# A change to a kernel

A Trainium2 kernel in raw Bass. Each change is traced through the code before it is run; then its result is given, and at the end why.

## The inputs

The reference program's inputs, by name, type and shape:

~~~text
L0_attn_x: float32 [4, 2048, 256]
L0_attn_rkv_w: float32 [1536, 256]
L0_attn_out_w: float32 [256, 512]
L0_attn_time_decay: float32 [256]
L0_attn_time_first: float32 [256]
L0_attn_time_decay_rev: float32 [256]
L0_attn_time_first_rev: float32 [256]
L0_ffn_gate_w: float32 [32, 256]
L0_ffn_gate_b: float32 [32]
L0_ffn_w1: float32 [32, 257, 1024]
L0_ffn_w2: float32 [32, 1025, 256]
L1_attn_wq: float32 [256, 256]
L1_attn_wk: float32 [256, 256]
L1_attn_wv: float32 [256, 256]
L1_ffn_router_prob: float32 [4, 512, 4]
L1_ffn_norm_w: float32 [256]
L1_ffn_norm_b: float32 [256]
L1_ffn_q_w: float32 [256, 256]
L1_ffn_q_b: float32 [256]
L1_ffn_k_w: float32 [256, 256]
L1_ffn_k_b: float32 [256]
L1_ffn_v_w: float32 [256, 256]
L1_ffn_v_b: float32 [256]
L1_ffn_o_w: float32 [256, 256]
L1_ffn_o_b: float32 [256]
~~~

## The kernel

This version passes the check below. Parts that the changes do not touch are left out, as marked.

~~~python
from contextlib import ExitStack
import concourse.bass as bass
from concourse import mybir
F32 = mybir.dt.float32
F32R = mybir.dt.float32r
ALU = mybir.AluOpType
ACT = mybir.ActivationFunctionType
AX_X = mybir.AxisListType.X
P = 128
B, T, D = 4, 2048, 256
TOK = B * T
GT = 512
J = GT // P
# ... lines 14 to 16 left out
def wait(eng, sem, value, step=None):
    if isinstance(value, int):
        if value > 0:
            eng.wait_ge(sem, value)
        return
    eng.wait_ge(sem, value)
    if step is not None:
        eng.sem_inc(step, 1)
# ... lines 25 to 37 left out
    def __init__(self, eng, sem, per_round, step=None):
        self.eng, self.sem, self.per, self.step = eng, sem, per_round, step
# ... lines 40 to 48 left out
    def link(self, ins, apart=False):
# ... lines 50 to 60 left out
    def sb(self, name, shape, dt=F32):
        return self.ctx.enter_context(self.nc.sbuf_tensor(f"{self.tag}_{name}", shape, dt))
    def ps(self, name, shape, dt=F32):
        return self.ctx.enter_context(self.nc.psum_tensor(f"{self.tag}_{name}", shape, dt))
    def sem(self, name):
        self.sems.append(self.nc.alloc_semaphore(name=f"{self.tag}_{name}"))
        return self.sems[-1]
def group(v, g):
    if isinstance(g, int):
        return v[g]
    n = len(v.shape)
    axes = " ".join("abcdef"[:n - 1])
    return v[bass.ds(g, 1)].rearrange(f"o {axes} -> (o a) {' '.join('abcdef'[1:n - 1])}")
def tokens(ap):
    return ap.rearrange("(g j p) n -> g p j n", j=J, p=P)
# ... lines 76 to 80 left out
        ins = nc.vector.bn_stats(stats[:, j, :], src[:, j, :])
    ch.link(ins, apart=True)
    for j in range(J):
        ins = nc.vector.bn_aggr(mv[:, j, :], stats[:, j, :])
# ... lines 85 to 88 left out
def ln_apply(nc, src, mv, rstd, dst):
    for j in range(J):
        ins = nc.vector.tensor_scalar(dst[:, j, :], src[:, j, :], mv[:, j, 0:1], rstd[:, j:j + 1],
                                      ALU.subtract, ALU.mult)
    return ins
def phase_norm_x(nc, x_v, ident_d, xnT_d):
    NX = 4
    with ExitStack() as ctx:
        m = Mem(nc, ctx, "nx")
        X = [m.sb(f"X{u}", [P, J, D]) for u in range(NX)]
# ... lines 99 to 103 left out
        RS = [m.sb(f"RS{u}", [P, J]) for u in range(2)]
# ... lines 105 to 108 left out
        const_ld, half_set, stat, var, eps, rs, xn_done, turned, xt = (m.sem(n) for n in (
            "const_ld", "half_set", "stat", "var", "eps", "rs", "xn_done", "turned", "xt"))
# ... lines 111 to 113 left out
        def _(sp):
            for g in range(NG):
                wait(sp, xn_done, g - NX + 1)
                sp.dma_start(X[g % NX][:, :, :], group(x_v, g)).then_inc(x_ld[g % NX], 16)
# ... lines 118 to 120 left out
        def _(pool):
            nc.gpsimd.memset(nhalf[:, :], -0.5).then_inc(half_set, 1)
            pool.wait_ge(half_set, 1)
            for g in range(NG):
                wait(pool, var, g + 1)
                nc.gpsimd.tensor_scalar(VE[g % 2][:, :], MV[g % 2][:, :, 1], EPS, None, ALU.add).then_inc(eps, 1)
                wait(pool, eps, g + 1)
                wait(pool, xn_done, g - 1)
                nc.gpsimd.tensor_tensor(RS[g % 2][:, :], VE[g % 2][:, :], nhalf[:, :], ALU.pow).then_inc(rs, 1)
# ... lines 130 to 142 left out
        def _(act):
            for g in range(NG):
# ... lines 145 to 149 left out
                act.dma_start(group(out_v, g), XT[u][:, :, :]).then_inc(t_st[u], 16)
# ... lines 151 to 153 left out
        def _(dve):
            def stats(g):
                wait(dve, x_ld[g % NX], 16 * (g // NX + 1))
                for j in range(J):
                    ins = nc.vector.bn_stats(ST[g % 2][:, j, :], X[g % NX][:, j, :])
                ins.then_inc(stat, 1)
                wait(dve, stat, g + 1)
                for j in range(J):
                    ins = nc.vector.bn_aggr(MV[g % 2][:, j, :], ST[g % 2][:, j, :])
                ins.then_inc(var, 1)
            def normed(g):
                wait(dve, rs, g + 1)
                wait(dve, turned, g - 1)
                for j in range(J):
                    ins = nc.vector.tensor_scalar(XN[g % 2][:, j, :], X[g % NX][:, j, :], MV[g % 2][:, j, 0:1],
                                                  RS[g % 2][:, j:j + 1], ALU.subtract, ALU.mult)
# ... lines 170 to 196 left out
def phase_attention(nc, tag, H, DH, scale, qk_d, v_d, out_d, ident_d, units=None):
# ... lines 198 to 269 left out
    with ExitStack() as ctx:
# ... lines 271 to 347 left out
        def _(sp):
# ... lines 349 to 360 left out
            def load(it, s):
# ... lines 362 to 364 left out
                for h in HALVES:
                    for k, part in enumerate((0, 0, 1)):
                        if it > 0:
                            sp.dma_start(QT[u][h + k * DH:h + (k + 1) * DH, :].bitcast(F32),
                                         group(qk_d[0, part], it)).then_inc(loaded[u], 16)
                    for k, part in enumerate((0, 1, 0)):
                        sp.dma_start(KT[u][h + k * DH:h + (k + 1) * DH, :].bitcast(F32),
                                     group(qk_d[1, part], it)).then_inc(loaded[u], 16)
                sp.dma_start(VS[u][:, :, :], group(v_d, it)).then_inc(loaded[u], 16)
# ... lines 374 to 380 left out
            def store(it, s):
                wait(sp, norm_done, it + 1, sp_step)
                if TWO:
                    sp.dma_start(out_d[it // H][:, :, it % H * DH:(it % H + 1) * DH], O[s % 2][:, :, :]).then_inc(ostored[s % 2], 16)
                    return
                for c, (bh, e) in enumerate(units[it]):
                    sp.dma_start(out_d[bh][:, e * W:(e + 1) * W],
                                 O[s % 2][c * DH:(c + 1) * DH, :]).then_inc(ostored[s % 2], 16)
# ... lines 389 to 405 left out
            def window(n, s):
# ... lines 407 to 410 left out
                if not isinstance(n, int) or n > 0:
                    store(n - 1, s + NBUF - 1)
# ... lines 413 to 415 left out
            store(N - 1, N - 1)
# ... lines 417 to 419 left out
        def _(pool):
# ... lines 421 to 432 left out
            def normalise_turned(it, s):
# ... lines 434 to 437 left out
                nc.gpsimd.tensor_tensor(out, fo[:, :, :, 0:DH],
                                        REC[s % 2][:, :, :].to_broadcast([P, W // P, NCH, DH]),
                                        ALU.mult).then_inc(norm_done, 1)
# ... lines 441 to 572 left out
        def _(act):
            if TWO:
                for h in HALVES:
                    for k, part in enumerate((0, 0, 1)):
                        act.dma_start(QT[0][h + k * DH:h + (k + 1) * DH, :].bitcast(F32),
                                      group(qk_d[0, part], 0)).then_inc(loaded[0], 16)
# ... lines 579 to 581 left out
            def exps(it, s, t):
# ... lines 583 to 588 left out
                nc.scalar.activation(PB[:, t % NPB, :], SP_[r][:, :],
                                     ACT.Exp, scale=scale).then_inc(exp_done, 1)
# ... lines 591 to 603 left out
            def put_sums(it):
# ... lines 605 to 608 left out
                nc.scalar.activation(L[:, :], LS[:, :], ACT.Exp, scale=-1.0).then_inc(rec_done, 1)
# ... lines 610 to 631 left out
        def _(dve):
# ... lines 633 to 649 left out
            def normalise(it, s):
# ... lines 651 to 653 left out
                nc.vector.tensor_tensor(O[s % 2][:, :], L[:, :], AVS[s % 2][:, :],
                                        ALU.mult).then_inc(norm_done, 1)
# ... lines 656 to 680 left out
def phase_wkv(nc, xnT_d, wT_d, decay_d, first_d, ident_d, ycat_d):
# ... lines 682 to 687 left out
    with ExitStack() as ctx:
# ... lines 689 to 703 left out
        pv, carry, num_done, den_done, d_done, n2_done, er_min, ln_r, ln_d, s_done, n_put, g_done, y_done = (
            m.sem(n) for n in ("pv", "carry", "num_done", "den_done", "d_done", "n2_done", "er_min", "ln_r", "ln_d",
                               "s_done", "n_put", "g_done", "y_done"))
# ... lines 707 to 724 left out
        def _(sp):
# ... lines 726 to 731 left out
            def store(b, n):
                dr, h, c = UNITS[n]
                wait(sp, y_done, NU * b + n + 1)
                sp.dma_start(y_v[b][dr * CC + h, :, span(dr, c):span(dr, c) + TC],
                             Y[n % 2][:, :]).then_inc(stored[n % 2], 16)
            load(0)
            for b in range(B):
                for n in range(NU):
# ... lines 740 to 742 left out
                    store(b, n)
# ... lines 744 to 746 left out
        def _(pe):
# ... lines 748 to 763 left out
            def numerator(b, n):
                g, s = NU * b + n, n % 2
                wait(pe, y_done, g)
# ... lines 767 to 781 left out
        def _(act):
# ... lines 783 to 786 left out
            def weights(b, n):
# ... lines 788 to 794 left out
                nc.scalar.activation(timed(ER[s][:, :], dr), PQ[2][:, :], ACT.Exp, scale=-1.0).then_inc(r_got, 1)
                wait(act, dd, g + 1)
                nc.scalar.activation(E1S[s][:, :], DL[s][:, :], ACT.Relu).then_inc(relu, 1)
                nc.scalar.activation(E2S[s][:, :], DL[s][:, :], ACT.Relu, scale=-1.0).then_inc(relu, 1)
                nc.scalar.activation(RHO[s][:, :], DL[s][:, :], ACT.Relu, bias=cz[:, j:j + 1],
                                     scale=-1.0).then_inc(relu, 1)
                wait(act, relu, 3 * g + 1)
                nc.scalar.activation(E1S[s][:, :], E1S[s][:, :], ACT.Exp, scale=-1.0).then_inc(ex, 1)
                wait(act, relu, 3 * g + 2)
                nc.scalar.activation(E2S[s][:, :], E2S[s][:, :], ACT.Exp, scale=-1.0).then_inc(ex, 1)
                wait(act, relu, 3 * g + 3)
                nc.scalar.activation(RHO[s][:, :], RHO[s][:, :], ACT.Exp, bias=cap[:, 0:1],
                                     scale=-1.0).then_inc(ex, 1)
            def gain(b, n):
                g, s = NU * b + n, n % 2
                wait(act, er_min, g + 1)
                nc.scalar.activation(ER[s][:, :], ER[s][:, :], ACT.Ln, bias=one[:, 0:1]).then_inc(ln_r, 1)
                wait(act, d_done, g + 1)
                nc.scalar.activation(PD[s][:, :], PD[s][:, :], ACT.Ln).then_inc(ln_d, 1)
                wait(act, y_done, g - 1)
                wait(act, s_done, g + 1)
                nc.scalar.activation(G[s][:, :], PD[s][:, :], ACT.Exp, scale=-1.0).then_inc(g_done, 1)
# ... lines 817 to 823 left out
        def _(pool):
            for g in range(B * NU):
# ... lines 826 to 830 left out
                nc.gpsimd.tensor_tensor(EV[s][:, :], E2S[s][:, :], V[s][:, :], ALU.mult).then_inc(pv, 1)
# ... lines 832 to 834 left out
                nc.gpsimd.tensor_tensor(T2[s][:, :], RHO[s][:, :], V[s][:, :], ALU.mult).then_inc(pv, 1)
        @block.vector
        def _(dve):
            dve.wait_ge(const_ld, 64)
            dve.wait_ge(w_exp, 1)
            nc.vector.tensor_scalar(w[:, :], w[:, :], -1.0, None, ALU.mult).then_inc(w_ready, 1)
            dve.wait_ge(w_ready, 1)
            nc.vector.scalar_tensor_tensor(out=cz[:, :], in0=w[:, :], scalar=-1.0, in1=u_[:, :], op0=ALU.mult,
# ... lines 843 to 857 left out
            def alpha(b, n):
# ... lines 859 to 863 left out
                nc.vector.tensor_tensor_scan(MN[s][:, 1:TC + 1], w[:, j:j + 1].to_broadcast([P, TC]),
# ... lines 865 to 873 left out
            def sums(b, n):
# ... lines 875 to 877 left out
                nc.vector.tensor_tensor_scan(DEN[s][:, 1:TC + 1], E1S[s][:, :], E2S[s][:, :], DEN[s][:, 0:1],
                                             ALU.mult, ALU.add).then_inc(den_done, 1)
# ... lines 880 to 884 left out
                nc.vector.tensor_tensor_scan(NUM[s][:, 1:TC + 1], E1S[s][:, :], EV[s][:, :], NUM[s][:, 0:1],
                                             ALU.mult, ALU.add).then_inc(num_done, 1)
# ... lines 887 to 899 left out
            def result(b, n):
                dr, h, c = UNITS[n]
                s, g = n % 2, NU * b + n
                wait(dve, n_put, g + 1)
                wait(dve, n2_done, g + 1)
                wait(dve, g_done, g + 1)
                wait(dve, stored[s], 8 * NU * b + 16 * (n // 2))
                nc.vector.tensor_tensor(timed(Y[s][:, :], dr), NP[:, :], G[s][:, :], ALU.mult).then_inc(y_done, 1)
            for b in range(B):
                for n in range(NU):
                    alpha(b, n)
                    if back(b, n, 2):
                        result(*back(b, n, 2))
# ... lines 913 to 918 left out
            result(B - 1, NU - 2)
# ... lines 920 to 922 left out
            result(*last)
# ... lines 924 to 926 left out
def phase_gate(nc, y_d, ow_d, x_d, xnew_d, rows, lg, ident_d, gw_d, gb_d):
    E4 = T // GT
    NGR = B * E4
    NX, NC = 3, 2 * CC
    tag = "r2"
    with ExitStack() as ctx:
        m = Mem(nc, ctx, tag)
        A = [m.sb(f"A{u}", [P, NC, GT]) for u in range(2)]
        X = [m.sb(f"X{u}", [P, J, D]) for u in range(NX)]
        XT = [m.sb(f"XT{u}", [P, CC, GT]) for u in range(2)]
        OW, OC = (m.sb(q, [P, NC, D]) for q in ("OW", "OC"))
# ... lines 938 to 944 left out
        GB = m.sb("GB", [B * EXPERTS, 1])
        PA = [m.ps(f"PA{u}", [P, J, D]) for u in range(2)]
        PT = m.ps("PT", [P, CC, GT])
        PG = m.ps("PG", [B * EXPERTS, GT])
        const_ld, ow_ld, half_set, o_stat, o_var, o_cent, a_done, stat0, stat1, var0, var1, eps0, eps1, rs0, rs1 = (
            m.sem(n) for n in ("const_ld", "ow_ld", "half_set", "o_stat", "o_var", "o_cent", "a_done", "stat0",
# ... lines 951 to 959 left out
        def _(sp):
            def load_a(g):
                wait(sp, a_done, g - 1)
                sp.dma_start(A[g % 2][:, :, :], group(y_d.rearrange("q p (g t) -> g p q t", t=GT), g))\
                    .then_inc(a_ld[g % 2], 16)
            def load_x(g):
# ... lines 966 to 968 left out
                sp.dma_start(X[u][:, :, :], group(tokens(x_d), g)).then_inc(x_ld[u], 16)
            def store(g):
                wait(sp, x_sum, g + 1)
                sp.dma_start(group(held(xnew_d), g), X[g % NX][:, :, :]).then_inc(x_st[g % NX], 16)
            sp.dma_start(OW[:, :, :], ow_d.rearrange("(q p) n -> p q n", p=P)).then_inc(ow_ld, 16)
# ... lines 974 to 981 left out
            for g in range(NGR):
# ... lines 983 to 985 left out
                store(g)
# ... lines 987 to 989 left out
        def _(pool):
            nc.gpsimd.memset(nhalf[:, :], -0.5).then_inc(half_set, 1)
            pool.wait_ge(half_set, 1)
# ... lines 993 to 1008 left out
        def _(pe):
            def source(g):
# ... lines 1011 to 1013 left out
                for j in range(J):
                    for q in range(NC):
                        ins = nc.tensor.matmul(PA[u][:, j, :], A[u][:, q, j * P:(j + 1) * P], OC[:, q, :],
                                               start=(q == 0), stop=(q == NC - 1))
                ins.then_inc(a_done, 1)
# ... lines 1019 to 1047 left out
        def _(act):
# ... lines 1049 to 1056 left out
            def take_logits(g):
                es = experts_of(g)
                wait(act, gated, g + 1)
                nc.scalar.activation(lg[es, g % E4 * GT:(g % E4 + 1) * GT], PG[es, :], ACT.Identity,
                                     bias=GB[es, 0:1]).then_inc(logits, 1)
# ... lines 1062 to 1068 left out
        def _(dve):
            def stats_a(g):
                wait(dve, a_done, g + 1)
                for j in range(J):
                    ins = nc.vector.bn_stats(ST0[:, j, :], PA[g % 2][:, j, :])
# ... lines 1074 to 1078 left out
            def add(g):
# ... lines 1080 to 1082 left out
                for j in range(J):
                    ins = nc.vector.scalar_tensor_tensor(out=X[u][:, j, :], in0=PA[g % 2][:, j, :],
                                                         scalar=RS0[:, j:j + 1], in1=X[u][:, j, :],
                                                         op0=ALU.mult, op1=ALU.add)
                ins.then_inc(x_sum, 1)
            def stats_x(g):
                wait(dve, x_sum, g + 1)
                for j in range(J):
                    ins = nc.vector.bn_stats(ST1[:, j, :], X[g % NX][:, j, :])
# ... lines 1092 to 1096 left out
            def normed(g):
                wait(dve, rs1, g + 1)
                for j in range(J):
                    ins = nc.vector.tensor_scalar(rows[:, g, j, :], X[g % NX][:, j, :], MV1[:, j, 0:1],
                                                  RS1[:, j:j + 1], ALU.subtract, ALU.mult)
                ins.then_inc(xn_done, 1)
            dve.wait_ge(ow_ld, 16)
            for q in range(NC):
                ins = nc.vector.bn_stats(OST[:, q, :], OW[:, q, :])
# ... lines 1106 to 1111 left out
            for q in range(NC):
                ins = nc.vector.tensor_scalar(OC[:, q, :], OW[:, q, :], OMV[:, q, 0:1], None, ALU.subtract)
# ... lines 1114 to 1121 left out
def phase_sliced(nc, ao_d, x_d, xnew_d, scales, ident_d, w_d, bias_d, nw_d, nb_d, qk_d, v_d):
    E4 = T // GT
    NGR = B * E4
    H, DH = HEADS2, DH2
    NX = 3
    tag = "r6"
    with ExitStack() as ctx:
        m = Mem(nc, ctx, tag)
        A = [m.sb(f"A{u}", [P, J, D]) for u in range(NX)]
        X = [m.sb(f"X{u}", [P, J, D]) for u in range(NX)]
# ... lines 1132 to 1141 left out
        NW, NB = (m.sb(q, [P, CC]) for q in ("NW", "NB"))
# ... lines 1143 to 1145 left out
        BCE = m.sb("BCE", [P, E4, 2 * CC])
# ... lines 1147 to 1153 left out
        const_ld, half_set, stat0, stat1, var0, var1, eps0, eps1, rs0, rs1 = (m.sem(n) for n in (
            "const_ld", "half_set", "stat0", "stat1", "var0", "var1", "eps0", "eps1", "rs0", "rs1"))
# ... lines 1156 to 1169 left out
        def _(sp):
            def load(g):
# ... lines 1172 to 1177 left out
                sp.dma_start(X[u][:, :, :], group(held(x_d), g)).then_inc(x_ld[u], 16)
            def store(g):
                u = g % 2
                wait(sp, xs_done, g + 1)
                sp.dma_start(group(held(xnew_d), g), XS[u][:, :, :]).then_inc(xs_st[u], 16)
            def store_qkv(g):
# ... lines 1184 to 1186 left out
                for a in range(2):
                    cs, k = (CC, P) if a else (len(rows(e)), rows(e)[0])
                    wait(sp, lo_done, so_far(g, CC * a + cs - 1))
                    for part, tile in enumerate((HI, LO)):
                        out = qk[a, part].rearrange("(c p) t -> p c t", p=P)
                        sp.dma_start(out[0:k, 0:cs, e * GT:(e + 1) * GT],
                                     tile[u][0:k, CC * a:CC * a + cs, :].bitcast(F32)).then_inc(l_st[u], 16)
# ... lines 1194 to 1199 left out
            with nc.allow_non_contiguous_dma(reason="columns of features"):
                sp.dma_start(BC[:, :], bias_d[0:2].rearrange("a (c p) -> p (a c)", p=P)).then_inc(const_ld, 16)
                sp.dma_start(NW[:, :], nw_d.rearrange("(c p) -> p c", p=P)).then_inc(const_ld, 16)
                sp.dma_start(NB[:, :], nb_d.rearrange("(c p) -> p c", p=P)).then_inc(const_ld, 16)
            sp.dma_start(BV[:, :], bias_d[2].partition_broadcast(P)).then_inc(const_ld, 16)
            load(1)
            for g in range(NGR):
                if g + 2 < NGR:
                    load(g + 2)
                store(g)
# ... lines 1210 to 1216 left out
        def _(pool):
            nc.gpsimd.memset(nhalf[:, :, :], -0.5).then_inc(half_set, 1)
            pool.wait_ge(half_set, 1)
# ... lines 1220 to 1224 left out
            def scale1(g):
                wait(pool, var1, g + 1)
                nc.gpsimd.tensor_scalar(VE1[:, 0, :], MV1[:, :, 1], 1.0 + EPS, EPS * EPS, ALU.mult,
# ... lines 1228 to 1237 left out
        def _(pe):
            pe.wait_ge(const_ld, 16 * 6)
            pe.wait_ge(nb_wide, CC)
            for e in range(E4):
                ks = rows(e)
                for q in range(2 * CC):
                    for c, k in enumerate(ks):
                        nc.tensor.matmul(PO[0][:, 0, e * 2 * CC + q:e * 2 * CC + q + 1],
                                         WQ[0:k, c, q * P:(q + 1) * P], NB[0:k, c:c + 1],
# ... lines 1247 to 1284 left out
        def _(act):
            def shifted(g):
# ... lines 1287 to 1290 left out
                for j in range(J):
                    ins = nc.scalar.activation(XS[u][:, j, :], X[g % NX][:, j, :], ACT.Identity,
                                               bias=NB0[u][:, j:j + 1])
# ... lines 1294 to 1298 left out
            def high(g):
                e, u = g % E4, g % 2
                wait(act, l_st[u], 80 * (g // 2))
                for a in range(2):
                    wait(act, proj, 2 * g + a + 1)
                    for c in range(CC if a else len(rows(e))):
                        q = a * CC + c
                        nc.scalar.activation(HI[u][:, q, :], PO[a][:, c, :], ACT.Identity,
                                             bias=BCE[:, e, q:q + 1]).then_inc(hi_done, 1)
# ... lines 1308 to 1313 left out
        def _(dve):
# ... lines 1315 to 1323 left out
            def add(g):
# ... lines 1325 to 1327 left out
                for j in range(J):
                    ins = nc.vector.scalar_tensor_tensor(out=X[u][:, j, :], in0=A[u][:, j, :], scalar=RS0[:, j:j + 1],
                                                         in1=X[u][:, j, :], op0=ALU.mult, op1=ALU.add)
                ins.then_inc(x_sum, 1)
                wait(dve, xs_done, g - 1)
                nc.vector.scalar_tensor_tensor(out=NB0[g % 2][:, :], in0=MV0[:, :, 0], scalar=-1.0, in1=RS0[:, :],
                                               op0=ALU.mult, op1=ALU.mult).then_inc(nb0_done, 1)
            def stats_x(g):
                wait(dve, x_sum, g + 1)
                for j in range(J):
                    ins = nc.vector.bn_stats(ST1[:, j, :], X[g % NX][:, j, :])
# ... lines 1339 to 1343 left out
            def inner(g):
# ... lines 1345 to 1347 left out
                for j in range(J):
                    ins = nc.vector.tensor_scalar(XI[u][:, j, :], X[g % NX][:, j, :], MV1[:, j, 0:1],
                                                  scales[:, g, 0, j:j + 1], ALU.subtract, ALU.mult)
# ... lines 1351 to 1360 left out
            def values(g):
                e, u = g % E4, g % 2
                wait(dve, vproj, g + 1)
                bv = BVE[:, e, :].rearrange("p (h d) -> p h d", d=DH).unsqueeze(2).to_broadcast([P, H, J, DH])
# ... lines 1365 to 1368 left out
            for c in range(CC):
                nc.vector.tensor_copy(NBB[:, c, :], NB[:, c:c + 1].to_broadcast([P, P])).then_inc(nb_wide, 1)
            for c in range(CC):
                nc.vector.tensor_scalar(WS[:, c, :], WQ[:, c, :], NW[:, c:c + 1], None, ALU.mult).then_inc(w_scaled, 1)
            for g in range(NGR):
# ... lines 1374 to 1378 left out
                if g == 0:
                    dve.wait_ge(b_put, 1)
                    nc.vector.tensor_tensor(BCE[:, :, :],
                                            PO[0][:, 0, 0:E4 * 2 * CC].rearrange("p (e q) -> p e q", q=2 * CC),
                                            BC[:, :].unsqueeze(1).to_broadcast([P, E4, 2 * CC]),
                                            ALU.add).then_inc(b_done, 1)
                    nc.vector.tensor_tensor(BVE[:, :, :], PV[:, :, :],
                                            BV[:, :].unsqueeze(1).to_broadcast([P, E4, D]), ALU.add).then_inc(b_done, 1)
# ... lines 1387 to 1392 left out
def phase_rope(nc, routed_d, eo_d, x_d, xnew_d, ident_d, w_d, rope_d, qk_d, v_d):
    E4 = T // GT
    NGR = B * E4
    H, DH = HEADS1, DH1
    VW = 32
    NX = 3
    NBK = T // P
    tag = "r4"
    with ExitStack() as ctx:
        m = Mem(nc, ctx, tag)
        A = [m.sb(f"A{u}", [EXPERTS, GT]) for u in range(NX)]
        X = [m.sb(f"X{u}", [P, J, D]) for u in range(NX)]
        XT = [m.sb(f"XT{u}", [P, CC, GT]) for u in range(2)]
        O, OC = (m.sb(q, [EXPERTS, B, D]) for q in ("O", "OC"))
# ... lines 1407 to 1424 left out
        PA = m.ps("PA", [P, J, D])
# ... lines 1426 to 1429 left out
        const_ld, w_ld, o_ld, half_set, mean_set, vb_set, o_stat, o_var, o_cent, w_mean, w_cent, tables = (
            m.sem(n) for n in ("const_ld", "w_ld", "o_ld", "half_set", "mean_set", "vb_set", "o_stat", "o_var",
                               "o_cent", "w_mean", "w_cent", "tables"))
        a_done, stat0, stat1, var0, var1, eps0, eps1, rs0, rs1, x_sum, turned, xt, half_turned = (m.sem(n) for n in (
            "a_done", "stat0", "stat1", "var0", "var1", "eps0", "eps1", "rs0", "rs1", "x_sum", "turned", "xt",
# ... lines 1435 to 1441 left out
        def _(sp):
            def load(g):
                b, e = divmod(g, E4)
                u = g % NX
                wait(sp, a_done, g - NX + 1)
# ... lines 1447 to 1450 left out
                sp.dma_start(X[u][:, :, :], group(held(x_d), g)).then_inc(x_ld[u], 16)
            def store(g):
                wait(sp, x_sum, g + 1)
                sp.dma_start(group(held(xnew_d), g), X[g % NX][:, :, :]).then_inc(x_st[g % NX], 16)
# ... lines 1455 to 1473 left out
            for g in range(NGR):
                if g + 2 < NGR:
                    load(g + 2)
                store(g)
# ... lines 1478 to 1486 left out
        def _(pool):
            nc.gpsimd.memset(nhalf[:, :], -0.5).then_inc(half_set, 1)
# ... lines 1489 to 1496 left out
            pool.wait_ge(half_set, 1)
# ... lines 1498 to 1534 left out
        def _(pe):
            def source(g):
# ... lines 1537 to 1539 left out
                for j in range(J):
                    ins = nc.tensor.matmul(PA[:, j, :], A[u][:, j * P:(j + 1) * P], OC[:, g // E4, :],
                                           start=True, stop=True)
                ins.then_inc(a_done, 1)
            def turn(g):
                wait(pe, x_sum, g + 1)
                for c in range(CC):
                    wait(pe, xt, CC * (g - 1) + c + 1)
                    for j in range(J):
                        ins = nc.tensor.transpose(PT[:, c, j * P:(j + 1) * P],
                                                  X[g % NX][:, j, c * P:(c + 1) * P], ident[:, :])
# ... lines 1551 to 1606 left out
        def _(act):
# ... lines 1608 to 1619 left out
            def values(g, q):
# ... lines 1621 to 1624 left out
                for jj in range(2):
                    j = 2 * q + jj
                    ins = nc.scalar.activation(VB[u][:, :, j, 0:DH], PV[:, jj, :].rearrange("p (h d) -> p h d", d=DH),
                                               ACT.Identity, scale=RS1[u][:, j:j + 1])
# ... lines 1629 to 1643 left out
        def _(dve):
            def stats_a(g):
                wait(dve, a_done, g + 1)
                for j in range(J):
                    ins = nc.vector.bn_stats(ST0[:, j, :], PA[:, j, :])
# ... lines 1649 to 1653 left out
            def add(g):
# ... lines 1655 to 1657 left out
                for j in range(J):
                    ins = nc.vector.scalar_tensor_tensor(out=X[u][:, j, :], in0=PA[:, j, :], scalar=RS0[:, j:j + 1],
                                                         in1=X[u][:, j, :], op0=ALU.mult, op1=ALU.add)
                ins.then_inc(x_sum, 1)
            def stats_x(g):
                wait(dve, x_sum, g + 1)
                for j in range(J):
                    ins = nc.vector.bn_stats(ST1[:, j, :], X[g % NX][:, j, :])
# ... lines 1666 to 1670 left out
            def rope(g, j):
# ... lines 1672 to 1674 left out
                cos, sin = (t[:, blk, :, :].unsqueeze(1).to_broadcast([P, 2 * H, DH // 2, 2]) for t in (COS, SIN))
                wait(dve, proj, n + 1)
                wait(dve, rs1, g + 1)
                nc.vector.scalar_tensor_tensor(out=ts, in0=qk[:, :, :, ::-1], scalar=RS1[u][:, j:j + 1], in1=sin,
                                               op0=ALU.mult, op1=ALU.mult).then_inc(crossed, 1)
                wait(dve, crossed, n + 1)
                nc.vector.scalar_tensor_tensor(out=qk, in0=qk, scalar=RS1[u][:, j:j + 1], in1=cos,
                                               op0=ALU.mult, op1=ALU.mult).then_inc(direct, 1)
# ... lines 1683 to 1708 left out
            for r in range(2):
                nc.vector.tensor_copy(COS[:, :, :, r], ROPE[:, :, 0, 1, :]).then_inc(tables, 1)
                nc.vector.tensor_scalar(SIN[:, :, :, r], ROPE[:, :, 1, 1, :], 2.0 * r - 1.0, None,
                                        ALU.mult).then_inc(tables, 1)
# ... lines 1713 to 1723 left out
def phase_experts(nc, rows, LG, w1_d, w2_d, pick_d, ident_d, w_d, o_d):
    HID = 1024
    NB, HC = T // P, HID // P
# ... lines 1727 to 1730 left out
    with ExitStack() as ctx:
# ... lines 1732 to 1735 left out
        WTS = m.sb("WTS", [P, NB, BE])
# ... lines 1737 to 1761 left out
        merged, ms_done, ms_turned, mts_done, me_done, pk_done, h_put, h_got, t_put, t_got, o_put, o_got, o_st = (
            m.sem(n) for n in ("merged", "ms_done", "ms_turned", "mts_done", "me_done", "pk_done", "h_put", "h_got",
                               "t_put", "t_got", "o_put", "o_got", "o_st"))
# ... lines 1765 to 1769 left out
        def _(sp):
# ... lines 1771 to 1793 left out
            for k in range(4):
                sp.dma_start(o_d.rearrange("b (g k) d -> k b g d", k=4)[k],
                             OS[32 * k:32 * k + B, :, :]).then_inc(o_st, 16)
            sp.wait_ge(w_st, 16)
            sp.wait_ge(o_st, 64)
# ... lines 1799 to 1807 left out
        def _(dve):
# ... lines 1809 to 1812 left out
            nc.vector.tensor_scalar(LG[:, :], LG[:, :], rtotal[:, 0:1], None, ALU.mult).then_inc(soft, 1)
# ... lines 1814 to 1819 left out
            for n in range(NB // HC):
# ... lines 1821 to 1839 left out
                if g == 0:
                    dve.wait_ge(zeroed, 6)
                nc.vector.tensor_copy(HT[:, :, :, 0:B], TP[:, :, :].rearrange("p c (k x) -> p c k x", k=4)
                                      [:, :, :, 0:B]).then_inc(t_got, 1)
            def result(g):
                wait(dve, o_put, g + 1)
                nc.vector.tensor_copy(OS[:, g, :], PO[:, 0:D]).then_inc(o_got, 1)
            operands(0)
            operands(1)
            for g in range(EG):
                hidden_turned(g)
                if g + 2 < EG:
                    operands(g + 2)
                result(g)
        @block.scalar
        def _(act):
            act.wait_ge(nmax_done, 1)
            nc.scalar.activation(LG[:, :], LG[:, :], ACT.Exp, bias=nmax[:, 0:1],
                                 accum_out=total[:, 0:1]).then_inc(exp_done, 1)
            for g in range(EG):
                wait(act, h_put, g + 1)
                wait(act, t_put, g)
                nc.scalar.activation(HS[:, :], PH[g % 2][:, :], ACT.Gelu).then_inc(h_got, 1)
        @block.tensor
        def _(pe):
            pe.wait_ge(const_ld, 64)
            pe.wait_ge(w_done, 1)
            for n in range(NB // HC):
                wait(pe, wt_got, n)
                for c in range(HC):
                    t = n * HC + c
                    ins = nc.tensor.transpose(TP[:, c, :], LG[:, t * P:(t + 1) * P], ident[:, :])
                ins.then_inc(wt_put, 1)
            pe.wait_ge(wt_got, NB // HC)
            for t in range(NB):
                for b in range(B):
                    ins = nc.tensor.matmul(PM[b * NE:(b + 1) * NE, 0:D], WTS[:, t, b * NE:(b + 1) * NE],
                                           rows[:, b * E4 + t // J, t % J, :], start=(t == 0), stop=(t == NB - 1))
            ins.then_inc(merged, 1)
            pe.wait_ge(ms_done, 1)
            for c in range(CC):
                ins = nc.tensor.transpose(TP[:, c, :], MS[:, c * P:(c + 1) * P], ident[:, :])
            ins.then_inc(ms_turned, 1)
            def hidden(g):
                u = g % 2
                wait(pe, me_done, g + 1)
                wait(pe, pk_done, g + 1)
                wait(pe, h_got, g - 1)
                wait(pe, w1_ld[u], 64 * (g // 2 + 1))
                for nh in range(HID // 512):
                    n = slice(nh * 512, (nh + 1) * 512)
                    for c in range(CC + 1):
                        for k in range(4):
                            lhsT, rhs = (ME[u][:, c, k, :], W1[u][:, k, c, n]) if c < CC else (PK[g % 3][:, k, :], B1[:, n])
                            ins = nc.tensor.matmul(PH[u][32 * k:32 * k + 32, n], lhsT, rhs,
                                                   start=(c == 0), stop=(c == CC))
                ins.then_inc(h_put, 1)
            def turn(g):
                wait(pe, h_got, g + 1)
                wait(pe, t_got, g)
                for c in range(HC):
                    ins = nc.tensor.transpose(TP[:, c, :], HS[:, c * P:(c + 1) * P], ident[:, :])
                ins.then_inc(t_put, 1)
            def out(g):
                u = g % 2
                wait(pe, t_got, g + 1)
                wait(pe, o_got, g)
                wait(pe, w2_ld[u], 64 * (g // 2 + 1))
                for c in range(HC + 1):
                    for k in range(4):
                        lhsT, rhs = (HT[:, c, k, :], W2[u][:, k, c, :]) if c < HC else (PK[g % 3][:, k, :], B2[:, :])
                        ins = nc.tensor.matmul(PO[32 * k:32 * k + 32, 0:D], lhsT, rhs,
                                               start=(c == 0), stop=(c == HC))
                ins.then_inc(o_put, 1)
            hidden(0)
            for g in range(EG):
                if g + 1 < EG:
                    hidden(g + 1)
                turn(g)
                out(g)
# ... lines 1920 to 1947 stand in the diff
        @block.sync
        def _(sp):
            def load_a(g):
                b, e = divmod(g, E4)
                ab = ao_d.rearrange("(b c h) d t -> b (h d) c t", b=B, c=CC)[b]
                cs = chunks(e)
                k = cs[0][1]
                wait(sp, a_done, g - 2)
                sp.dma_start(AT[g % 3][0:k, 0:len(cs), :],
                             ab[0:k, 0:len(cs), e * GT:(e + 1) * GT]).then_inc(a_ld[g % 3], 16)
            def load_x(g):
                wait(sp, y_done, g - NX + 1)
# ... lines 1960 to 1987 stand in the diff
                wait(pe, z_done, g - 1)
                for j in range(J):
# ... lines 1990 to 1996 stand in the diff
            def rest(g):
                e, u = g % E4, g % 2
                if e == 0:
                    return
                wait(act, x_ld[g % NX], 16 * (g // NX + 1))
                wait(act, xo_done, g - NZ + 1)
                for j in range(J):
                    ins = nc.scalar.activation(Z[g % NZ][:, j, D >> e:D], X[g % NX][:, j, D >> e:D], ACT.Identity,
                                               scale=scales[:, g, 1, j:j + 1])
                ins.then_inc(rest_done, 1)
            rest(1)
            for g in range(NGR):
# ... lines 2009 to 2034 stand in the diff
                    ins = nc.vector.scalar_tensor_tensor(out=Z[g % NZ][:, j, 0:mm], in0=X[g % NX][:, j, 0:mm],
                                                         scalar=scales[:, g, 1, j:j + 1], in1=PA[u][:, j, 0:mm],
                                                         op0=ALU.mult, op1=ALU.add)
                ins.then_inc(z_done, 1)
            def stats(g):
                wait(dve, z_done, g + 1)
                wait(dve, rest_done, g - g // E4)
                for j in range(J):
                    ins = nc.vector.bn_stats(ST[g % 2][:, j, :], Z[g % NZ][:, j, :])
                ins.then_inc(stat, 1)
                wait(dve, stat, g + 1)
# ... lines 2046 to 2069 stand in the diff
    xnT = dram("xnT", [CC, P, TOK])
    ycat = dram("ycat", [2 * CC, P, TOK])
    x1, x2, x3 = (dram(n, [TOK, D]) for n in ("x1", "x2", "x3"))
    routed = dram("routed", [B, EXPERTS, T])
    expert_out = dram("expert_out", [B, EXPERTS, D])
    qk1 = dram("qk1", [2, 2, B * HEADS1, DH1, T])
    v1 = dram("v1", [B * HEADS1, P, T // P, 32])
    ao1 = dram("ao1", [B, P, T // P, D])
    qk2 = dram("qk2", [2, 2, B * HEADS2, DH2, T])
    v2 = dram("v2", [B * HEADS2, P, T // P, 32])
    ao2 = dram("ao2", [B * HEADS2, DH2, T])
    ident = d["ident"]
    with nc.sbuf_tensor("scales", [P, NG, 2, J], F32) as scales:
        phase_norm_x(nc, tokens(d["x"]), ident, xnT)
        phase_wkv(nc, xnT, d["rkv_w"], d["decay"], d["first"], ident, ycat)
        with nc.sbuf_tensor("rows", [P, NG, J, D], F32) as rows, nc.sbuf_tensor("lg", [B * EXPERTS, T], F32) as lg:
            phase_gate(nc, ycat, d["out_w"], d["x"], x1, rows, lg, ident, d["gate_w"], d["gate_b"])
            phase_experts(nc, rows, lg, d["w1"], d["w2"], d["pick"], ident, routed, expert_out)
        phase_rope(nc, routed, expert_out, x1, x2, ident, d["wqkv1"], d["rope"], qk1, v1)
        phase_attention(nc, "at1", HEADS1, DH1, DH1 ** -0.5, qk1, v1, ao1, ident)
        phase_sliced(nc, ao1, x2, x3, scales, ident, d["wqkv2"], d["bias2"], d["norm_w"], d["norm_b"], qk2, v2)
        phase_attention(nc, "at2", HEADS2, DH2, D ** -0.5, qk2, v2, ao2, ident, units=sliced_units())
        phase_final(nc, ao2, d["o_w"], d["o_b"], scales, x3, out_d)
def kernel(**inputs):
    import numpy as _np
    import concourse.bacc as _bacc
    from concourse.bass_utils import run_bass_kernel_spmd as _run
    a = {k: _np.asarray(v) for k, v in inputs.items()}
    def columns(name):
        return _np.stack([a[name], a[name + "_rev"]]).reshape(2 * CC, P).T
    def selector(dh):
        width = 32 if dh + 1 <= 32 else 64
        return (_np.arange(P)[:, None] % width == _np.arange(dh + 1)[None, :]).astype(_np.float32)
    freq = (1.0 / 10000.0 ** (_np.arange(0, DH1, 2, dtype=_np.float32) / DH1)).astype(_np.float32)
    angle = _np.outer(_np.arange(T, dtype=_np.float32), freq)
    rope = _np.stack([_np.cos(angle), _np.sin(angle)], 1)
    rope = _np.stack([rope * DH1 ** -0.5, rope], 2).reshape(T // P, P, 2, 2, DH1 // 2)
    arrays = {
        "x": a["L0_attn_x"].reshape(TOK, D),
        "rkv_w": a["L0_attn_rkv_w"].T,
        "decay": columns("L0_attn_time_decay"),
        "first": columns("L0_attn_time_first"),
        "out_w": a["L0_attn_out_w"].T,
        "gate_w": a["L0_ffn_gate_w"].T,
        "gate_b": a["L0_ffn_gate_b"].reshape(EXPERTS, 1),
        "w1": a["L0_ffn_w1"],
        "w2": a["L0_ffn_w2"],
        "wqkv1": _np.concatenate([a["L1_attn_wq"].T, a["L1_attn_wk"].T, a["L1_attn_wv"].T], 1),
        "wqkv2": _np.concatenate([a["L1_ffn_q_w"].T, a["L1_ffn_k_w"].T, a["L1_ffn_v_w"].T], 1),
        "bias2": _np.stack([a["L1_ffn_q_b"], a["L1_ffn_k_b"], a["L1_ffn_v_b"]]),
        "norm_w": a["L1_ffn_norm_w"],
        "norm_b": a["L1_ffn_norm_b"],
        "o_w": a["L1_ffn_o_w"].T,
        "o_b": a["L1_ffn_o_b"],
        "ident": _np.eye(P, dtype=_np.float32),
        "pick": _np.repeat(_np.eye(EXPERTS, dtype=_np.float32)[:, :, None], B, axis=2),
        "rope": rope.transpose(1, 0, 2, 3, 4).astype(_np.float32),
        "sel1": selector(DH1),
        "sel2": selector(DH2),
    }
    nc = _bacc.Bacc("TRN2", target_bir_lowering=False, num_devices=1)
    feed, views = {}, {}
    for name, v in arrays.items():
        feed[f"in_{name}"] = _np.ascontiguousarray(v)
        views[name] = nc.dram_tensor(f"in_{name}", v.shape, F32, kind="ExternalInput").ap()
    out_d = nc.dram_tensor("out_0", (TOK, D), F32, kind="ExternalOutput").ap()
    sandwich(nc, views, out_d)
    result = _run(nc, [feed], core_ids=[0]).results[0]["out_0"]
    return result.reshape(B, T, D)
~~~

## The check

Each version is built for the chip and then run in the instruction-level simulator with its race detector on. The run must end, and the outputs must be finite and agree with the reference within bounds. A version can fail by a data race, a semaphore race, a deadlock, NaN or inf, wrong values, a read of memory that it has not written, or a refusal by the build. The simulator fills memory that was never written with NaN and refuses most reads of bytes that still belong to an earlier tile.

## Change 1, to the kernel above

~~~diff
--- before.py
+++ after.py
@@ -1920,28 +1920,29 @@
 def phase_final(nc, ao_d, ow_d, ob_d, scales, x_d, out_d):
     E4 = T // GT
     NGR = B * E4
-    NX, NZ = 4, 3
+    NX, NZ, NO = 4, 3, 3
     tag = "fin"
     with ExitStack() as ctx:
         m = Mem(nc, ctx, tag)
         AT = [m.sb(f"AT{u}", [P, CC, GT]) for u in range(3)]
         X = [m.sb(f"X{u}", [P, J, D]) for u in range(NX)]
         Z = [m.sb(f"Z{u}", [P, J, D]) for u in range(NZ)]
-        XO = [m.sb(f"XO{u}", [P, J, D]) for u in range(2)]
+        XO = [m.sb(f"XO{u}", [P, J, D]) for u in range(NO)]
         OW = m.sb("OW", [P, CC, D])
-        OB = m.sb("OB", [P, D])
+        OB = m.sb("OB", [1, D])
+        ONE = m.sb("ONE", [1, P])
         ST = [m.sb(f"ST{u}", [P, J, 6]) for u in range(2)]
         MV = [m.sb(f"MV{u}", [P, J, 2]) for u in range(2)]
         VE = [m.sb(f"VE{u}", [P, J]) for u in range(2)]
         nhalf = m.sb("nhalf", [P, J])
         RS, NB = ([m.sb(f"{q}{u}", [P, J]) for u in range(2)] for q in ("RS", "NB"))
         PA = [m.ps(f"PA{u}", [P, J, D]) for u in range(2)]
-        ow_ld, ob_ld, half_set, a_done, biased, z_done, rest_done, stat, var, eps, rs, y_done, nb_done, xo_done = (
-            m.sem(n) for n in ("ow_ld", "ob_ld", "half_set", "a_done", "biased", "z_done", "rest_done", "stat", "var",
+        ow_ld, ob_ld, half_set, one_set, a_done, z_done, rest_done, stat, var, eps, rs, y_done, nb_done, xo_done = (
+            m.sem(n) for n in ("ow_ld", "ob_ld", "half_set", "one_set", "a_done", "z_done", "rest_done", "stat", "var",
                                "eps", "rs", "y_done", "nb_done", "xo_done"))
         x_ld = [m.sem(f"x_ld{u}") for u in range(NX)]
         a_ld = [m.sem(f"a_ld{u}") for u in range(3)]
-        o_st = [m.sem(f"o_st{u}") for u in range(2)]
+        o_st = [m.sem(f"o_st{u}") for u in range(NO)]
         block = ctx.enter_context(nc.Block())
         def chunks(e):
             return [(c, min(P, (D >> e) - c * P)) for c in range(CC) if (D >> e) > c * P]
@@ -1960,28 +1961,40 @@
                 sp.dma_start(X[g % NX][:, :, :], group(held(x_d), g)).then_inc(x_ld[g % NX], 16)
             sp.dma_start(OW[:, :, :], ow_d.rearrange("(c p) n -> p c n", p=P)).then_inc(ow_ld, 16)
             load_a(0)
-            sp.dma_start(OB[:, :], ob_d.partition_broadcast(P)).then_inc(ob_ld, 16)
+            sp.dma_start(OB[:, :], ob_d.partition_broadcast(1)).then_inc(ob_ld, 16)
             load_x(0)
             load_a(1)
             load_x(1)
             load_x(2)
+            def store(g):
+                wait(sp, y_done, g + 1)
+                sp.dma_start(group(tokens(out_d), g), XO[g % NO][:, :, :]).then_inc(o_st[g % NO], 16)
             for g in range(2, NGR):
                 load_a(g)
                 if g + 1 < NGR:
                     load_x(g + 1)
+                if g > 2:
+                    store(g - 3)
+            for g in range(NGR - 3, NGR):
+                store(g)
+            for u in range(NO):
+                sp.wait_ge(o_st[u], 16 * len(range(u, NGR, NO)))
         @block.gpsimd
         def _(pool):
+            nc.gpsimd.memset(ONE[:, :], 1.0).then_inc(one_set, 1)
             nc.gpsimd.memset(nhalf[:, :], -0.5).then_inc(half_set, 1)
             pool.wait_ge(half_set, 1)
             for g in range(NGR):
                 wait(pool, var, g + 1)
                 nc.gpsimd.tensor_scalar(VE[g % 2][:, :], MV[g % 2][:, :, 1], EPS, None, ALU.add).then_inc(eps, 1)
                 wait(pool, eps, g + 1)
-                wait(pool, nb_done, g - 1)
+                wait(pool, xo_done, g - 1)
                 nc.gpsimd.tensor_tensor(RS[g % 2][:, :], VE[g % 2][:, :], nhalf[:, :], ALU.pow).then_inc(rs, 1)
         @block.tensor
         def _(pe):
             pe.wait_ge(ow_ld, 16)
+            pe.wait_ge(ob_ld, 16)
+            pe.wait_ge(one_set, 1)
             for g in range(NGR):
                 e, u = g % E4, g % 2
                 wait(pe, a_ld[g % 3], 16 * (g // 3 + 1))
@@ -1990,7 +2003,8 @@
                     cs = chunks(e)
                     for c, k in cs:
                         ins = nc.tensor.matmul(PA[u][:, j, 0:D >> e], AT[g % 3][0:k, c, j * P:(j + 1) * P],
-                                               OW[0:k, c, 0:D >> e], start=(c == 0), stop=(c == len(cs) - 1))
+                                               OW[0:k, c, 0:D >> e], start=(c == 0), stop=False)
+                    ins = nc.tensor.matmul(PA[u][:, j, 0:D >> e], ONE[:, :], OB[:, 0:D >> e], start=False, stop=True)
                 ins.then_inc(a_done, 1)
         @block.scalar
         def _(act):
@@ -2009,26 +2023,17 @@
                 u = g % 2
                 if g + 2 < NGR:
                     rest(g + 2)
-                wait(act, y_done, g + 1)
                 wait(act, nb_done, g + 1)
-                wait(act, o_st[u], 16 * (g // 2))
-                for j in range(J):
-                    ins = nc.scalar.activation(XO[u][:, j, :], Z[g % NZ][:, j, :], ACT.Identity, bias=NB[u][:, j:j + 1])
+                wait(act, o_st[g % NO], 16 * (g // NO))
+                for j in range(J):
+                    ins = nc.scalar.activation(XO[g % NO][:, j, :], Z[g % NZ][:, j, :], ACT.Identity,
+                                               bias=NB[u][:, j:j + 1], scale=RS[u][:, j:j + 1])
                 ins.then_inc(xo_done, 1)
-                wait(act, xo_done, g + 1)
-                act.dma_start(group(tokens(out_d), g), XO[u][:, :, :]).then_inc(o_st[u], 16)
-            for u in range(2):
-                act.wait_ge(o_st[u], 8 * NGR)
         @block.vector
         def _(dve):
             def add(g):
                 u, mm = g % 2, D >> g % E4
-                if g == 0:
-                    dve.wait_ge(ob_ld, 16)
                 wait(dve, a_done, g + 1)
-                nc.vector.tensor_tensor(PA[u][:, :, 0:mm], PA[u][:, :, 0:mm],
-                                        OB[:, 0:mm].unsqueeze(1).to_broadcast([P, J, mm]), ALU.add).then_inc(biased, 1)
-                wait(dve, biased, g + 1)
                 wait(dve, x_ld[g % NX], 16 * (g // NX + 1))
                 wait(dve, xo_done, g - NZ + 1)
                 for j in range(J):
@@ -2046,24 +2051,26 @@
                 for j in range(J):
                     ins = nc.vector.bn_aggr(MV[g % 2][:, j, :], ST[g % 2][:, j, :])
                 ins.then_inc(var, 1)
-            def result(g):
+            def shift(g):
                 u = g % 2
                 wait(dve, rs, g + 1)
                 wait(dve, xo_done, g - 1)
                 nc.vector.scalar_tensor_tensor(out=NB[u][:, :], in0=MV[u][:, :, 0], scalar=-1.0, in1=RS[u][:, :],
                                                op0=ALU.mult, op1=ALU.mult).then_inc(nb_done, 1)
-                wait(dve, stat, g + 1)
-                for j in range(J):
-                    ins = nc.vector.scalar_tensor_tensor(out=Z[g % NZ][:, j, :], in0=Z[g % NZ][:, j, :], scalar=RS[u][:, j:j + 1],
-                                                         in1=X[g % NX][:, j, :], op0=ALU.mult, op1=ALU.add)
-                ins.then_inc(y_done, 1)
+            def result(g):
+                wait(dve, xo_done, g + 1)
+                nc.vector.tensor_tensor(XO[g % NO][:, :, :], XO[g % NO][:, :, :], X[g % NX][:, :, :],
+                                        ALU.add).then_inc(y_done, 1)
             add(0)
             stats(0)
             for g in range(NGR):
                 if g + 1 < NGR:
                     add(g + 1)
                     stats(g + 1)
-                result(g)
+                shift(g)
+                if g > 0:
+                    result(g - 1)
+            result(NGR - 1)
 def sandwich(nc, d, out_d):
     def dram(name, shape):
         return nc.dram_tensor(name, shape, F32, kind="Internal").ap()
~~~

### Trace

1. The hunks, in order.
   - Hunk 1: NO=3 slots for `XO` and `o_st`; `OB` shrinks to [1, D]; new `ONE` [1, P]; semaphore `biased` goes and `one_set` comes.
   - Hunk 2: `OB` loads one row; SP gains `store` and the final `o_st` waits; Pool sets `ONE`, and its `RS` write waits on `xo_done` instead of `nb_done`; PE waits for `ob_ld` and `one_set`.
   - Hunk 3: a K=1 bias matmul closes each group in `PA[u]`.
   - Hunk 4: ACT computes Z*RS+NB into `XO[g % NO]`; its y_done wait and DMAs go; DVE loses the bias add on `PA`.
   - Hunk 5: `result` splits into `shift` (NB) and `result` (XO += X), the latter one trip late.

2. Constants: E4=4, NGR=16, NX=4, NZ=3, NO=3. SBUF growth is one 4096-byte `XO` slot plus 512 bytes for `ONE`. `AT` 12288, `X` 16384, `Z` 12288, `XO` 12288, `OW` 2048, `OB` 1024 and `ONE` 512 come to about 57 KB with `scales` small beside them, far under 208 KiB. `PA` is two tiles of 4096 bytes, two banks each, as before. Semaphores here are 14+4+3+3=24, one more than before.

3. Who writes the new operands? `ONE` is filled by `memset(ONE[:, :], 1.0).then_inc(one_set, 1)`, and PE does `wait_ge(one_set, 1)`. `OB` is filled by one DMA on `ob_ld`, and PE waits for 16, the full count. `partition_broadcast(1)` gives a [1, 256] source for a [1, 256] tile. The old DVE reader of `OB` is gone, together with its wait and `biased`.

4. Is the bias matmul legal and right? lhsT is `ONE` [1,128], rhs `OB` [1,mm], output 128 partitions by mm columns, all fp32 from SBUF into PSUM. The K values are 128+128, 128, 64, 32 for e=0..3, then K=1; all begin at partition 0, so the row tile always starts at row 0 and no two different row positions write one bank at once. For e=0 the flags are start at c=0, none at c=1, then the bias with start=False.

5. Could a start clear bits that the bias needs? j=0 and j=1 share a bank (256 fp32 each). The Trainium skill's PSUM page says first_mm clears the bits of the whole bank in the written quadrants. The loop finishes j=0 with its bias before j=1 issues its start, and matmuls complete in program order. At each bias matmul, columns 0:mm have their bits set by that j's c=0 matmul, so it adds. Later clears touch bits, not data. The sum equals the former `PA + OB[:, 0:mm]`.

6. PA reuse: group g on PE waits `z_done` g-1, i.e. add(g-2) has finished reading `PA[g%2]`. add(g) waits `a_done` g+1. DVE no longer writes `PA`. While PE fills one pair of banks, DVE reads only the other. For g=2: z_done 1; for g=15: z_done 14. No bank conflict.

7. Z slots. add(n) and rest(n) both wait `xo_done` n-2, so xo(n-3), the last reader of `Z[n%3]`, is finished. The bn_stats read of n-3 precedes it through var, rs, nb_done. ACT's xo(g) needs add(g), rest(g): stats(g) waits z_done g+1 and rest_done g-g//4 (g=3: 3, g=4: 3, g=15: 12), then var, rs and nb_done carry that to ACT. The removed y_done wait covered an in-place Z write that no longer exists.

8. Does ACT race on `RS` or `NB`? xo(g) waits only nb_done g+1. shift(g) first waits rs g+1, so the Pool write is ordered before it. For the overwrite, Pool at g waits xo_done g-1: xo(g-2) has read `RS[u]`, and it had waited for shift(g-2), the other reader. shift(g) waits xo_done g-1 before rewriting `NB[u]`. The old nb_done wait would have been too weak with the new `scale=RS`; the new one covers both readers.
   MV[g%2] is rewritten in stats(g), after shift(g-2), whose rs wait also puts Pool's MV and VE reads behind it.

9. XO slots: is the in-place add exposed? xo(n) waits `o_st[n%3]` at 16*(n//3): n=2: 0; n=3: 16, store(0); n=15: 80, stores 0,3,6,9,12. result(n) waits xo_done n+1; store(n) waits y_done n+1. Thus ACT write, DVE add, DMA read and next ACT write form a chain. store(n) cannot be issued before xo(n) has passed its o_st wait, so one DMA at a time uses each o_st semaphore.

10. X slots: load_x(n) waits y_done n-3, that is result(n-4), now the last reader. rest(n-4) and add(n-4) precede it through rest_done and the DVE chain. x_ld therefore also has one load outstanding per slot, and both its waiters have passed.

11. Deadlock on the early stores? SP trip g issues load_a(g) (a_done g-2), load_x(g+1) (y_done g-2), store(g-3) (y_done g-2).
    - Trip 3 needs result(0), which DVE runs in trip 1 after add(2), stats(2), shift(1). Those need loads a2 and x2, issued by SP trip 2, and xo(0), which itself waits for shift(0) only and stands behind rest(1) and rest(2) on ACT. It proceeds.
    - Middle, DVE trip g: add(g+1) needs a(g+1), issued in SP trip g+1 after store(g-3); result(g-3) ran in DVE trip g-2. rest(g+1) sits in ACT trip g-1 before xo(g-1), and needs x(g+1), behind result(g-3), behind xo(g-3) in ACT trip g-3. No cycle.
    - ACT trip g: rest(g+2) needs load_x(g+2), SP trip g+1, y_done g-1: result(g-2), DVE trip g-1, needing shift(g-1) and xo(g-2). stats(g) ahead of it needs rest(g), ACT trip g-2. All earlier in ACT order.
    - xo(g) needs store(g-3), SP trip g, itself needing result(g-3). Fine.

12. The end: SP's loop stores 0..12, then 13, 14, 15. DVE's last trip runs shift(15), result(14), and then result(15). Final waits are 96, 80, 80, for 6, 5, 5 stores, matching `len(range(u, 16, 3))`.

13. Values and legality: ACTIVATE gives scale*in+bias, so XO = Z*RS + NB with NB = -mean*RS, then X is added; before it was Z*RS + X, then NB. Same result up to rounding. Per-partition scale and bias pointers are allowed. result's two SBUF inputs start in partition 0; add has one PSUM input.

14. Nothing found survives. The riskiest new access is ACT's `scale=RS[u]` read against Pool's rewrite two groups later, which `wait(pool, xo_done, g - 1)` closes; next is the in-place XO add, closed by xo_done, y_done and o_st. The forecast is a pass, with the residual doubt on builder behaviour for the K=1 matmul.

Verdict before the run: it passes the check (chance of passing: 93 in 100).

### Result

The version passed the check. It also gave the right result on a Trainium2 chip.

## Why change 1 passed

A near version failed with a data race:

~~~text
RaceCondition: Single-core race (core 0)
WRITE(fin_RS0) without proper synchronization with prior op READ(fin_RS0) which is Activation instruction #6063, but this WRITE is only synchronized with Activation instructions through #6062.
Prior Instruction I-68226 : ACT Activation wait:S[fin_nb_done]>=1 out=[dt.float32@fin_XO0_set:[[1024, 128], [1, 256]]] in=[dt.float32@fin_Z0_set:[[1024, 128], [1, 256]], dt.float32@fin_NB0_set:[[4, 128], [1, 1]], dt.float32@fin_RS0_set:[[4, 128], [1, 1]], 0] func=ActivationFunctionType.Identity 
[cut]
~~~

From that version to this one:

~~~diff
--- before.py
+++ after.py
@@ -1989,5 +1989,5 @@
                 nc.gpsimd.tensor_scalar(VE[g % 2][:, :], MV[g % 2][:, :, 1], EPS, None, ALU.add).then_inc(eps, 1)
                 wait(pool, eps, g + 1)
-                wait(pool, nb_done, g - 1)
+                wait(pool, xo_done, g - 1)
                 nc.gpsimd.tensor_tensor(RS[g % 2][:, :], VE[g % 2][:, :], nhalf[:, :], ALU.pow).then_inc(rs, 1)
         @block.tensor
~~~

The easiest place to break was `RS[u]`. ACT now reads it through `scale=RS[u][:, j:j + 1]`, while Pool rewrites the same slot two groups later. In the near version Pool waited on `wait(pool, nb_done, g - 1)`. At g=2 that is nb_done 1, which shows only that shift(0) has finished; ACT's xo(0) merely starts on the same event. That ordered Pool behind the DVE reader but not behind ACT.

The message fits. It names a WRITE of fin_RS0 against Activation #6063, which waits `S[fin_nb_done]>=1`, writes fin_XO0 and reads fin_Z0, fin_NB0 and fin_RS0, with order reaching only #6062. #6063 is likely the j=0 instruction of xo(0). The write is not named; it is likely Pool's `ALU.pow` instruction at g=2.

In this version `wait(pool, xo_done, g - 1)` needs xo_done 1 at g=2, and `ins.then_inc(xo_done, 1)` sits on the last of xo(0)'s four activations. ACT had itself waited for shift(0), so one wait covers both readers. In the kernel before the change ACT did not read `RS` at all: its readers for group g-2 were all on DVE ahead of stats(g), whose var count Pool also waits for. The rule, a rewrite must follow every reader's completion, comes from the code and the message.

The trace in hindsight. The forecast was right. Step 8 decided it: "The old nb_done wait would have been too weak" is what the near version's message shows.

One false detail, in step 11: "loads a2 and x2, issued by SP trip 2". Only `load_a(2)` is issued there; `load_x(2)` stands before the loop, and trip 2 issues `load_x(3)`. The argument against a cycle survives, as x2 comes earlier still.

Recounting gives 24 semaphores, z_done 14 and rest_done 12 at g=15, o_st 80 before xo(15), and final waits 96, 80, 80, as the trace has them. The result settles the doubt in step 14 about the K=1 matmul. All of `phase_final` is printed; of the left-out lines the trace needs only constants such as `CC`, whose value 2 follows from the printed shapes.

To carry over. When an operand moves into an instruction on another engine, check that the wait before the buffer's rewrite counts that engine's completion, not the event that merely lets it start.
